# A change to a kernel

A Trainium2 kernel in raw Bass. Each change is traced through the code before it is run; then its result is given, and at the end why.

## The inputs

From the reference program:

~~~python
kernel_name = 'mk_cond_seq_d4_seqx_r4_98c09a'
~~~

The reference program's inputs, by name, type and shape:

~~~text
x: float32 [2, 1024, 256]
cond_1024: float32 [2, 256]
L0_cond_attention_weights: float32 [256, 16]
L0_cond_temperature: float32 [1, 1, 16]
L0_cond_values: float32 [256, 16, 64]
L0_cond_operator: float32 [1024, 256]
L0_cond_ff1: float32 [512, 256]
L0_cond_ff1_bias: float32 [1, 1, 256]
L0_cond_ff2: float32 [256, 256]
L0_cond_ff2_bias: float32 [1, 1, 256]
L0_cond_ln_gamma: float32 [256]
L0_cond_ln_beta: float32 [256]
L1_cond_norm1_w: float32 [256]
L1_cond_film1_w: float32 [256, 512]
L1_cond_film1_b: float32 [512]
L1_cond_q_w: float32 [256, 256]
L1_cond_q_b: float32 [256]
L1_cond_k_w: float32 [256, 256]
L1_cond_k_b: float32 [256]
L1_cond_v_w: float32 [256, 256]
L1_cond_v_b: float32 [256]
L1_cond_proj_w: float32 [256, 256]
L1_cond_proj_b: float32 [256]
L1_cond_norm2_w: float32 [256]
L1_cond_film2_w: float32 [256, 512]
L1_cond_film2_b: float32 [512]
L1_cond_mlp_w1: float32 [256, 1024]
L1_cond_mlp_b1: float32 [1024]
L1_cond_mlp_w2: float32 [1024, 256]
L1_cond_mlp_b2: float32 [256]
L2_cond_ln_g: float32 [256]
L2_cond_ln_b: float32 [256]
L2_cond_Wg: float32 [256, 256]
L2_cond_bg: float32 [256]
L2_cond_Wb: float32 [256, 256]
L2_cond_bb: float32 [256]
L2_cond_Wqkv: float32 [768, 256]
L2_cond_bqkv: float32 [768]
L2_cond_Wp: float32 [256, 256]
L2_cond_bp: float32 [256]
L2_cond_W1: float32 [1024, 256]
L2_cond_b1: float32 [1024]
L2_cond_W2: float32 [256, 1024]
L2_cond_b2: float32 [256]
L3_cond_W_ada: float32 [256, 256]
L3_cond_b_ada: float32 [256]
L3_cond_ln1_g: float32 [256]
L3_cond_ln1_b: float32 [256]
L3_cond_Wqkv: float32 [3072, 256]
L3_cond_qn_g: float32 [64]
L3_cond_qn_b: float32 [64]
L3_cond_kn_g: float32 [64]
L3_cond_kn_b: float32 [64]
L3_cond_Wout: float32 [256, 1024]
L3_cond_mlp_g: float32 [256]
L3_cond_mlp_b: float32 [256]
L3_cond_Wgate: float32 [8, 256]
L3_cond_fc1s: float32 [8, 1024, 256]
L3_cond_b1s: float32 [8, 1024]
L3_cond_fc2s: float32 [8, 256, 1024]
L3_cond_b2s: float32 [8, 256]
~~~

## The kernel

This version passes the check below. Parts that the changes do not touch are left out, as marked.

~~~python
from contextlib import ExitStack
import concourse.bass as bass
from concourse import mybir
F32 = mybir.dt.float32
BF16 = mybir.dt.bfloat16
F32R = mybir.dt.float32r
U32 = mybir.dt.uint32
I32 = mybir.dt.int32
ALU = mybir.AluOpType
ACT = mybir.ActivationFunctionType
AX = mybir.AxisListType
P = 128
B, S, D = 2, 1024, 256
T = B * S // P
TB = S // P
KF = D // P
C = 512
NC = B * S // C
TC = C // P
H = 16
# ... lines 21 to 23 left out
CT = CAP // P
class Semaphores:
    def __init__(self, nc):
        self.nc, self.held = nc, []
    def sem(self, name):
        self.held.append(self.nc.alloc_semaphore(name=name))
        return self.held[-1]
# ... lines 31 to 37 left out
    def __init__(self, nc, sems, name):
        self.nc, self.sems, self.name, self.ctx = nc, sems, name, ExitStack()
# ... lines 40 to 44 left out
    def sb(self, name, shape, dt=F32):
        return self.ctx.enter_context(self.nc.sbuf_tensor(f"{self.name}_{name}", shape, dt))
    def ps(self, name, shape=(P, C), dt=F32):
        return self.ctx.enter_context(self.nc.psum_tensor(f"{self.name}_{name}", list(shape), dt))
    def sem(self, name):
        return self.sems.sem(f"{self.name}_{name}")
# ... lines 51 to 54 left out
    def __init__(self, s, g, w, banks):
        self.g, self.w, self.banks, M = g, w, banks, self.M
        self.fw = [s.sb(f"film_w{i}", [P, KF, 2 * D]) for i in range(2)]
        self.fb = [s.sb(f"film_b{i}", [P, M]) for i in range(2)]
        self.nw = [s.sb(f"film_n{i}", [P, KF]) for i in range(2)]
        self.raw = s.sb("film_raw", [P, 2, M, B])
        self.loaded, self.summed, self.read, self.made = (s.sem(f"film_{n}") for n in ("loaded", "summed", "read", "made"))
    def sp_load(self, sp):
        w = self.w
        for kf in range(KF):
# ... lines 65 to 88 left out
                dve.tensor_scalar(g["gain"][:, i, k, :], raw[:, i, k, :], 1.0, nw[i][:, k:k + 1],
                                  ALU.add, ALU.mult).then_inc(self.made, 1)
                dve.tensor_copy(g["shift"][:, i, k, :], raw[:, i, KF + k, :]).then_inc(self.made, 1)
# ... lines 92 to 94 left out
    HD = 64
    def __init__(self, s, g, w2, w3, film, banks):
        self.g, self.w2, self.w3, self.film, self.banks = g, w2, w3, film, banks
# ... lines 98 to 107 left out
        self.steps = 0
    def sp_load(self, sp):
        g, w2, w3 = self.g, self.w2, self.w3
        for t_, src in ((self.wgT, w2["WgT"]), (self.wbT, w2["WbT"]), (self.waT, w3["WadaT"])):
            sp.dma_start(t_[:, :, :], src.rearrange("(k p) n -> p k n", p=P)).then_inc(self.loaded, 16)
        for t_, src in ((self.lg, w2["lng"]), (self.lb, w2["lnb"]), (self.bg, w2["bg"]), (self.bb, w2["bb"]),
                        (self.ba, w3["bada"]), (self.l1b, w3["l1b"]), (self.l1g, w3["l1g"])):
            sp.dma_start(t_[:, :], columns(src), allow_slow_non_contiguous=True).then_inc(self.loaded, 16)
        for t_, src in ((self.rlg, w2["lng"]), (self.rlb, w2["lnb"]), (self.rbg, w2["bg"]), (self.rbb, w2["bb"])):
# ... lines 117 to 121 left out
        for t_, src in ((g["mlpg"], w3["mlpg"]), (g["mlpb"], w3["mlpb"])):
# ... lines 123 to 152 left out
    def step(self, dve, ins):
        self.steps += 1
        ins.then_inc(self.step_, 1)
        dve.wait_ge(self.step_, self.steps)
# ... lines 157 to 167 left out
            self.step(dve, dve.tensor_scalar(g["shift3"][:, k, :], colb[:, (2 * KF + k) * B:(2 * KF + k + 1) * B],
                                             self.ba[:, k:k + 1], self.l1b[:, k:k + 1], ALU.add, ALU.add))
        dve.tensor_copy(g["gain3"][:, :, :], self.l1g[:, :].unsqueeze(2).broadcast_to([P, KF, B])).then_inc(self.read, 1)
# ... lines 171 to 190 left out
class CentredWeights:
    HD = 64
    NQ = 3 * H * 64
    def __init__(self, s, g, w):
        self.g, self.w = g, w
        self.raw = s.sb("centre_raw", [P, self.NQ])
        self.tree, self.mean = s.sb("centre_tree", [P, 2 * H, self.HD // 2]), s.sb("centre_mean", [P, 2 * H])
        self.sums = 0
        self.loaded, self.kept, self.totals, self.means, self.centred, self.rounded, self.rest = (
            s.sem(f"centre_{n}") for n in ("loaded", "kept", "totals", "means", "centred", "rounded", "rest"))
# ... lines 201 to 214 left out
        qk = self.raw[:, 0:2 * H * self.HD].rearrange("p (n d) -> p n d", d=self.HD)
        src, n = qk, self.HD // 2
# ... lines 217 to 233 left out
def layer0(nc, sems, g, x, w, w1, w2, w3, nt):
    EPS_ATT, EPS_LN = 1e-30, 1e-6
    FT = H * 64 // P
    with Stage(nc, sems, "l0") as s:
        X, xT = g["X"], g["xT"]
        aw = s.sb("aw", [P, KF, H])
        val = [s.sb(f"val_{n}", [P, KF, H * 64], F32R) for n in ("hi", "lo")]
        op = [s.sb(f"op_{n}", [P, FT, D], F32R) for n in ("hi", "lo")]
        ff1 = s.sb("ff1", [P, 2 * KF, D])
        ff1o = [s.sb(f"ff1o_{n}", [P, KF, D], F32R) for n in ("hi", "lo")]
        ff2 = s.sb("ff2", [P, KF, D])
        temp = s.sb("temp", [H, 1])
# ... lines 246 to 249 left out
        cp = [s.sb(f"csum_{n}", [P, KF, C], F32R) for n in ("hi", "lo")]
# ... lines 251 to 258 left out
        ap = [s.sb(f"aT_{n}", [P, 3, C], F32R) for n in ("hi", "lo")]
        oT = s.sb("oT", [P, KF, C])
        oTp = [s.sb(f"oT_{n}", [P, KF, C], F32R) for n in ("hi", "lo")]
# ... lines 262 to 264 left out
        st, mv, rstd = s.sb("st", [P, T, 6]), s.sb("mv", [P, T, 2]), s.sb("rstd", [P, T])
# ... lines 266 to 270 left out
        later = LaterGains(s, g, w2, w3, film, bank[6:8])
# ... lines 272 to 279 left out
        ahead, madei, xturned, xcopied, xcopied_a = (s.sem(n) for n in ("l1_weights", "ident_made", "x_turned", "x_copied", "x_copied_odd"))
        xloaded = [s.sem(f"x_loaded{c}") for c in range(NC)]
        scores = [bank[n] for n in (0, 1, 6, 7)]
        ident = g["ident"]
# ... lines 284 to 451 left out
            def score(c):
                pe.wait_ge(xcopied, c + 1)
                pe.wait_ge(xcopied_a, c + 1)
                for kf in range(KF):
                    mm = pe.matmul(scores[c][0:H, :], aw[:, kf, :], xT[:, kf, c * C:(c + 1) * C],
                                   start=kf == 0, stop=kf == KF - 1)
                mm.then_inc(atts, 1)
# ... lines 459 to 547 left out
        def _(dve):
            n_ch = [0]
            def step(ins):
                n_ch[0] += 1
                ins.then_inc(ch, 1)
                dve.wait_ge(ch, n_ch[0])
# ... lines 554 to 581 left out
            PIECES = 4
# ... lines 583 to 625 left out
            for c in range(NC):
# ... lines 627 to 661 left out
                for t in range(TC):
# ... lines 663 to 665 left out
                    to = X if c == NC - 1 else res
                    dve.tensor_tensor(to[:, tt, :], bank[4 + t // 2][:, (t % 2) * D:(t % 2 + 1) * D], res[:, tt, :],
# ... lines 668 to 678 stand in the diff
    OWN = 0
    def __init__(self, s, X, gain, shift, ident, banks, eps, mean=True, bufs=2, name="norm"):
        self.X, self.gain, self.shift, self.ident, self.banks = X, gain, shift, ident, banks
        self.eps, self.mean, self.bufs = eps, mean, bufs
        self.st, self.mv = s.sb(f"{name}_st", [P, T, 6]), s.sb(f"{name}_mv", [P, T, 2])
        self.rstd, self.sq = s.sb(f"{name}_rstd", [P, T]), s.sb(f"{name}_sq", [P, T])
        self.xn = s.sb(f"{name}_xn", [P, 2 * TC, D])
        self.out = s.sb(f"{name}_out", [P, bufs, KF, C])
        self.chain, self.inverse, self.root = s.sem(f"{name}_chain"), s.sem(f"{name}_inverse"), s.sem(f"{name}_root")
        self.normed, self.turned, self.ready = s.sem(f"{name}_normed"), s.sem(f"{name}_turned"), s.sem(f"{name}_ready")
        self.steps = 0
    def slot(self, c, t):
        return self.xn[:, (c % 2) * TC + t, :]
    def step(self, dve, ins):
        self.steps += 1
        ins.then_inc(self.chain, 1)
        dve.wait_ge(self.chain, self.steps)
    def dve_stats(self, dve, c):
        ts = slice(c * TC, (c + 1) * TC)
# ... lines 698 to 715 left out
    def act_root(self, act, c):
        act.wait_ge(self.inverse, c + 1 - self.OWN)
        ts = slice(c * TC, (c + 1) * TC)
        act.activation(self.rstd[:, ts], self.rstd[:, ts], ACT.Sqrt).then_inc(self.root, 1)
# ... lines 720 to 736 left out
        for kf in range(KF):
# ... lines 738 to 743 left out
        for kf in range(KF):
# ... lines 745 to 751 left out
    def __init__(self, sems, carry, X, eps, mean, name):
        self.X, self.eps, self.mean, self.bufs, self.steps = X, eps, mean, 2, 0
        at = self.SMALL
        self.xnA = carry[:, self.FIRST].rearrange("p (t d) -> p t d", d=D)
        self.st = carry[:, at:at + 6 * T].rearrange("p (t n) -> p t n", n=6)
        self.mv = carry[:, at + 6 * T:at + 8 * T].rearrange("p (t n) -> p t n", n=2)
        self.rstd, self.sq = carry[:, at + 8 * T:at + 9 * T], carry[:, at + 9 * T:at + 10 * T]
        self.chain, self.inverse, self.root, self.normed, self.turned, self.ready = (sems.sem(f"{name}_{n}") for n in (
            "chain", "inverse", "root", "normed", "turned", "ready"))
    def attach(self, s, gain, shift, ident, banks):
        self.gain, self.shift, self.ident, self.banks = gain, shift, ident, banks
        self.xnB = s.sb("norm_xn", [P, TC, D])
        self.out = s.sb("norm_out", [P, self.bufs, KF, C])
        return self
    def slot(self, c, t):
        return (self.xnB if c % 2 else self.xnA)[:, t, :]
# ... lines 768 to 772 left out
def layer1_qkv(nc, sems, g, w, norm):
    with Stage(nc, sems, "l1qkv") as s:
        full, vf = s.sb("qk", [P, 2 * KF, C]), s.sb("v", [P, TC, D])
        X = g["X"]
        wq, wk, wv = (g[f"l1_{n}"] for n in ("qw", "kw", "vw"))
        st, mv, rstd = s.sb("l0_st", [P, TC, 6]), s.sb("l0_mv", [P, TC, 2]), s.sb("l0_rstd", [P, TC])
# ... lines 779 to 782 left out
        nt = norm.attach(s, g["gain"][:, 0], g["shift"][:, 0], g["ident"], bank[0:2])
        chain0, inverse0, root0, gained0, done0 = (s.sem(f"l0_{n}") for n in ("chain", "inverse", "root", "gained", "done"))
        loaded, scaled, qks, qkc, vs, vc, qkh, qkl, vh, vl = (s.sem(n) for n in (
            "loaded", "bias_scaled", "qk_sum", "qk_copied", "v_sum", "v_copied", "qk_hi", "qk_lo", "v_hi", "v_lo"))
# ... lines 787 to 901 left out
        X, qp, kp, vp, ident = g["X"], g["qp"], g["kp"], g["vp"], g["ident"]
        wp, bp = s.sb("wp", [P, KF, D]), g["l1_bp"]
        prob = s.sb("prob", [P, 2, S])
        pT = [s.sb(f"pT_{n}", [P, 2, TB, C], F32R) for n in ("hi", "lo")]
        oT = g["l1_oT"]
        nmax, total, inv = (s.sb(n, [P, T]) for n in ("nmax", "total", "inv"))
        score = [s.ps(f"score{i}", (P, S)) for i in range(2)]
        ring = [s.ps(f"ring{i}") for i in range(2)]
        ob = [s.ps(f"out{i}") for i in range(KF)]
        (loaded, xbs, scores, maxes, exps, filled, his, emptied, outs, outc, inverse) = (s.sem(n) for n in (
            "loaded", "bias_added", "scores", "maxes", "exps", "ring_filled", "turned_hi", "ring_emptied", "out_sum",
            "out_copied", "inverse"))
        ahead = s.sem("mlp_weights")
# ... lines 915 to 1049 left out
def layer1_mlp(nc, sems, g, w, w2nd, norm, nxt):
    F = 4 * D // P
    with Stage(nc, sems, "l1mlp") as s:
        X = g["X"]
# ... lines 1054 to 1057 left out
        yp = [s.sb(f"y_{n}", [P, 2, F, C], F32R) for n in ("hi", "lo")]
        w1p = [s.sb(f"w1_{n}", [P, KF, 4 * D], F32R) for n in ("hi", "lo")]
        w2p = [s.sb(f"w2_{n}", [P, F, D], F32R) for n in ("hi", "lo")]
        xp = [s.sb(f"x_{n}", [P, 2, KF, C], F32R) for n in ("hi", "lo")]
        bank = [s.ps(f"bank{i}") for i in range(8)]
        nt = norm.attach(s, g["gain"][:, 1], g["shift"][:, 1], g["ident"], bank[0:2])
# ... lines 1064 to 1216 left out
    LAG = 3
    N = B * H
# ... lines 1219 to 1254 left out
        def store(n):
            sp.wait_ge(self.ocopied, n + 1)
            for c in range(2):
                sp.dma_start(self.out[n, :, c * C:(c + 1) * C],
                             self.osb[c * self.hd:(c + 1) * self.hd, n % 2, :]).then_inc(self.stored[n % 2], 16)
# ... lines 1260 to 1277 left out
        def score(g):
            n, t = divmod(g, TB)
            u = n % 2
            if t == 0:
                self.need(pe, self.loaded[u], (n // 2 + u) * 16 * self.LOADS)
            self.need(pe, self.exps, g - 1)
            for i, (x, y) in enumerate(PASSES):
                for c in range(2):
                    r = slice(c * self.hd, (c + 1) * self.hd)
                    mm = pe.matmul(self.score[t % 2][:, c * C:(c + 1) * C], self.Q[u][r, x, t * P:(t + 1) * P],
                                   self.K[u][r, y, :], start=i == 0, stop=i == 2)
            mm.then_inc(self.scores, 1)
# ... lines 1290 to 1373 left out
def load_pair(sp, tiles, parts, m, hd, loaded):
    (K, Q), (q, k) = tiles, parts
    for h in range(2):
        n, r = 2 * m + h, 64 * h
        sp.dma_start(Q[r:r + 2 * hd, :].bitcast(F32), q[n, :, :, :].rearrange("p d s -> (p d) s")).then_inc(loaded, 16)
        sp.dma_start(K[r + hd:r + 3 * hd, :].bitcast(F32), k[n, :, :, :].rearrange("p d s -> (p d) s")).then_inc(loaded, 16)
        sp.dma_start(Q[r + 2 * hd:r + 3 * hd, :].bitcast(F32), q[n, 0, :, :]).then_inc(loaded, 16)
        sp.dma_start(K[r:r + hd, :].bitcast(F32), k[n, 0, :, :]).then_inc(loaded, 16)
class NarrowPairs:
    LAG = 2
    N = B * H // 2
    SLOTS = 4
    EARLY = 2
    LOADS = 8
# ... lines 1388 to 1394 stand in the diff
        self.Q = self.Q + [s.sb("Q3", [P, S], F32R)]
        self.vs = s.sb("vs", [P, self.SLOTS, 2, TB, self.mw])
# ... lines 1397 to 1405 left out
        self.stored = [s.sem(f"stored{i}") for i in range(2)]
        (self.constants, self.staged, self.rowsums, self.maxes, self.high, self.split, self.turned, self.shifted,
         self.scores, self.exps, self.mixed, self.ocopied) = (s.sem(n) for n in (
# ... lines 1409 to 1414 stand in the diff
    def there(self, m):
# ... lines 1416 to 1421 stand in the diff
        def load(m):
            u = m % self.SLOTS
            self.need(sp, self.scores, 4 * TB * (m - self.SLOTS + 1))
            load_pair(sp, (self.K[u], self.Q[u]), (self.q, self.k), m, hd, self.loaded[u])
        def store(m):
            o = m % 2
            sp.wait_ge(self.ocopied, m + 1)
            for h in range(2):
                for c in range(2):
                    r = self.mw * (2 * h + c)
                    sp.dma_start(self.out[2 * m + h, :, c * C:(c + 1) * C], self.osb[r:r + hd, o, :]).then_inc(self.stored[o], 16)
            sp.dma_start(self.sums[2 * m:2 * m + 2, :].rearrange("a (c w) -> (a c) w", w=C),
                         self.osb[hd:P:self.mw, o, :]).then_inc(self.stored[o], 16)
        def place_shift(m):
            u = m % self.SLOTS
            sp.wait_ge(self.turned, m + 1)
            for h in range(2):
                for q in range(4):
# ... lines 1440 to 1445 stand in the diff
        for m in self.TURNS:
            if m == 3:
                self.side.sp_load(sp, 1)
                self.side.sp_load_rest(sp)
# ... lines 1450 to 1467 left out
        for u in range(2):
            sp.wait_ge(self.stored[u], 16 * self.STORES * self.N // 2)
    def pe_program(self, pe):
        def row(m, t, h, c):
            u, r = m % self.SLOTS, 64 * h
# ... lines 1473 to 1478 stand in the diff
            if c == 1:
                mm.then_inc(self.rowsums, 1)
        def ahead_of_scores(t, h, c):
# ... lines 1482 to 1491 stand in the diff
                      self.Q[u][r:r + self.SPLIT + 2, c * C:(c + 1) * C], start=True, stop=True).then_inc(self.scores, 1)
        def mix(m, k, part):
            g = TB * m + k
            if part == 0:
# ... lines 1496 to 1507 left out
        for m in self.TURNS:
            for k in range(TB):
                mr, tr = self.ahead(m, k)
                for phase in range(2):
                    for c in range(2):
# ... lines 1513 to 1530 stand in the diff
                mr, tr = self.ahead(m, k)
                if m == self.N - 3 and k == 2:
                    self.first.dve_inverse(dve, 0)
                if not self.there(mr):
# ... lines 1535 to 1540 left out
                if tr == TB - 1:
# ... lines 1542 to 1544 left out
                    parts = self.parts_nm[:, :].rearrange("p (h a t) -> p h a t", h=2, a=2)
# ... lines 1546 to 1551 left out
        temp = self.side.raw[:, 0:TC * D].rearrange("p (t d) -> p t d", d=D)
        temps = [lambda t: self.tokens.nt.slot(0, t), lambda t: temp[:, t, :]]
        for c in range(NC // B):
            self.first.dve_divide(dve, c)
        dve.wait_ge(self.first.xbs, T)
        for c in range(NC // B):
# ... lines 1558 to 1564 stand in the diff
    def act_program(self, act):
        def ocopy(m):
# ... lines 1567 to 1584 stand in the diff
    def pool_program(self, pool):
        for u in range(self.SLOTS):
            pool.memset(self.vs[:, u, :, :, :], 1.0 / self.vscale).then_inc(self.constants, 1)
        for m in range(self.N):
# ... lines 1589 to 1594 left out
            for h in range(2):
                ins = pool.tensor_copy(self.vs[:, m % self.SLOTS, h, :, 0:self.hd], self.V[:, 2 * m + h, :, :])
# ... lines 1597 to 1599 left out
def layer2_qkv(nc, sems, g, w, norm):
    HD = D // H
    with Stage(nc, sems, "l2qkv") as s:
        X, V, wT = g["X"], g["V2"], g["w2qkvT"]
        wv_ = wT[:, :].rearrange("p (k m c) -> p k c m", k=KF, c=3)
# ... lines 1605 to 1634 stand in the diff
            for u in range(NarrowPairs.SLOTS):
                for h in range(2):
                    pool.memset(g["l2K"][u][64 * h + 32:64 * h + 64, :].bitcast(F32), 1.0).then_inc(ones, 1)
                    pool.wait_ge(ones, 2 * u + h + 1)
        @block.scalar
        def _(act):
            nt.act_scale(act, 0)
            def qk(c):
# ... lines 1643 to 1682 left out
        def _(dve):
# ... lines 1684 to 1686 left out
            def split(c):
# ... lines 1688 to 1696 left out
                for t in range(TC):
                    dve.wait_ge(vs, c * 2 + t // 2 + 1)
                    dve.tensor_tensor(V[:, b * H:(b + 1) * H, (c * TC + t) % TB, :],
                                      bank[6 + t // 2][:, (t % 2) * D:(t % 2 + 1) * D].rearrange("p (h d) -> p h d", h=H),
                                      bv, ALU.add).then_inc(vc, 1)
            for c in range(NC):
# ... lines 1703 to 1711 stand in the diff
        def _(sp):
            heads.sp_program(sp)
# ... lines 1714 to 1725 left out
class HeadsToTokens:
    J = H * 64 // P
    PIECES, LOADS = J * D // C, 4
    def __init__(self, sems, g, out):
        self.out, self.raw, self.wT = out, g["o3T"], g["w3oT"]
        self.parts = [g["w3o_hi"], g["w3o_lo"]]
        self.loaded = [sems.sem(f"l3o_loaded{c}") for c in range(NC)]
        self.high, self.split = sems.sem("l3o_weights_hi"), sems.sem("l3o_weights_lo")
# ... lines 1734 to 1743 left out
def project_out(nc, sems, g, name, o):
    J, W = o.J, 32
# ... lines 1746 to 1849 left out
class ResultsL2:
    HD, J = D // H, KF
# ... lines 1852 to 1871 left out
    def pool_bias(self, pool):
        X = self.g["X"]
# ... lines 1874 to 1882 left out
    def dve_inverse(self, dve, b):
        sm = self.g["l2_sums"][:, b, :]
        dve.wait_ge(self.sl[b], 16)
        dve.reciprocal(sm, sm).then_inc(self.inverted[b], 1)
# ... lines 1887 to 1889 left out
    def sp_inverses(self, sp, b):
        sp.wait_ge(self.kept[b], 16)
        for c in range(b * NC // B, (b + 1) * NC // B):
# ... lines 1893 to 1895 left out
            for j in range(self.J):
                src = self.g["inverses"][b * H + j * n:b * H + (j + 1) * n, at:at + C]
                sp.dma_start(self.inv[:, c % (NC // B), j, :],
                             src.unsqueeze(1).broadcast_to([n, self.HD, C])).then_inc(self.inv_loaded[c], 16)
    def dve_divide(self, dve, c):
        dve.wait_ge(self.loaded[c], 16 * self.J)
        dve.wait_ge(self.inv_loaded[c], 16 * self.J)
        for j in range(self.J):
            o = self.piece(c, j)
            dve.tensor_tensor(o, o, self.inv[:, c % (NC // B), j, :], ALU.mult).then_inc(self.divided, 1)
# ... lines 1906 to 1912 stand in the diff
        self.rstd, self.var, self.tmp = (small[:, at + i * T:at + (i + 1) * T] for i in (8, 9, 10))
        self.outs, self.added, self.chain, self.inverse, self.root, self.scaled, self.shifted, self.done = (
            sems.sem(f"l2_{n}") for n in ("product", "added", "chain", "inverse", "root", "scaled", "shifted", "done"))
    def pe_out(self, pe, c, bank, t0, t1):
        J, wo = self.o.J, self.g["w2pT"]
        pe.wait_ge(self.o.divided, (c + 1) * J)
        for t in range(t0, t1):
            for jj in range(J):
                mm = pe.matmul(bank[:, t * D:(t + 1) * D], self.o.piece(c, jj)[:, t * P:(t + 1) * P],
                               wo[:, jj * D:(jj + 1) * D], start=jj == 0, stop=jj == J - 1)
            if t % 2 == 1:
                mm.then_inc(self.outs, 1)
    def step(self, dve, ins):
        self.steps += 1
        ins.then_inc(self.chain, 1)
        dve.wait_ge(self.chain, self.steps)
    def dve_residual(self, dve, c, bank):
        for t in range(TC):
            tt = c * TC + t
            dve.wait_ge(self.outs, tt // 2 + 1)
# ... lines 1933 to 1938 stand in the diff
        for i, t in enumerate(range(c * TC, (c + 1) * TC)):
            dve.wait_ge(self.chain, self.steps + i + 1)
# ... lines 1941 to 1956 stand in the diff
            dve.scalar_tensor_tensor(temp(t), self.X[:, tt, :], self.mv[:, tt, 0:1],
                                     self.g["rgain2"][:, tt // TB, :], ALU.subtract, ALU.mult).then_inc(self.scaled, 1)
    def pool_shift(self, pool, c):
        for t in range(c * TC, (c + 1) * TC):
# ... lines 1961 to 1985 stand in the diff
        b = c * C // S
        if c >= self.bufs:
            act.wait_ge(self.split, (c - self.bufs + 1) * KF)
# ... lines 1989 to 1993 left out
    def dve_split(self, dve, c):
        for kf in range(KF):
            dve.wait_ge(self.written, c * KF + kf + 1)
            dve.wait_ge(self.ready, c * KF + kf + 1)
            dve.tensor_tensor(self.parts[1][:, c % self.bufs, kf, :], self.out[:, c % self.bufs, kf, :],
                              self.parts[0][:, c % self.bufs, kf, :].bitcast(F32), ALU.subtract).then_inc(self.split, 1)
    def wait_split(self, eng, c):
# ... lines 2001 to 2019 stand in the diff
            "qk_sum", "qk_copied", "squared", "v_sum", "v_copied", "chain", "inverse", "root", "normed", "turned",
# ... lines 2021 to 2026 stand in the diff
            o.sp_results(sp, 1)
# ... lines 2028 to 2045 left out
        def _(pe):
            def turn(tt, i):
# ... lines 2048 to 2051 left out
                for j in range(8):
                    for h in range(2):
                        r = slice(h * P // 2, (h + 1) * P // 2)
                        mm = pe.transpose(tb[:, h * C + j * P // 2:h * C + (j + 1) * P // 2],
                                          xn[r, i * W + j * P:i * W + (j + 1) * P], ident[r, r])
                        if j == 7:
                            mm.then_inc(turned, 1)
# ... lines 2059 to 2065 stand in the diff
                    if tt >= 1 and half == 0:
                        if i < 2:
                            pe.wait_ge(squared, (tt - 1) * 2 + i + 1)
# ... lines 2069 to 2074 stand in the diff
                                           start=kf == 0 and p_ == 0, stop=kf == KF - 1 and p_ == 2)
                    if half:
# ... lines 2077 to 2094 left out
        def _(act):
# ... lines 2096 to 2101 left out
            for tt in range(T):
# ... lines 2103 to 2122 left out
                act.wait_ge(inverse, tt + 1)
                if tt == 0:
                    act.wait_ge(epsd, 1)
# ... lines 2126 to 2135 stand in the diff
        @block.vector
        def _(dve):
            n = [0]
            def step(ins):
                n[0] += 1
                ins.then_inc(ch, 1)
                dve.wait_ge(ch, n[0])
            def scaled(tt, i):
                dve.wait_ge(turned, 2 * (2 * tt + i + 1))
                if tt >= 1:
                    dve.wait_ge(los, 2 * (tt - 1) + i + 1)
# ... lines 2147 to 2157 stand in the diff
                    nt.dve_split(dve, LATER[tt])
                dve.wait_ge(squared, (tt + 1) * 2)
                dve.tensor_reduce(ss[:, u, :], sq[:, :].rearrange("p (n d) -> p n d", d=HD), AX.X, ALU.add).then_inc(inverse, 1)
                if tt >= 1:
                    scaled(tt - 1, 1)
                dve.wait_ge(root, tt + 1)
                step(dve.reciprocal(rstd[:, u, :], rstd[:, u, :]))
# ... lines 2165 to 2196 stand in the diff
                    pool.wait_ge(his, 2 * tt + i + 1)
                    pool.tensor_tensor(lo[:, i, :], full[:, i, :], hi[:, i, :].bitcast(F32), ALU.subtract).then_inc(los, 1)
class ExpertWeights:
    F = 4 * D // P
    QW = 4
    def __init__(self, nc, sems, sb, w):
        self.w = w
        F = self.F
        self.n1, self.n2 = sb("moe_n1", [P, 2, KF * 4 * D]), sb("moe_n2", [P, 2, F * D])
        self.w1T = [sb(f"moe_w1T_{n}", [P, 2, KF * 4 * D], F32R) for n in ("hi", "lo")]
        self.w2T = [sb(f"moe_w2T_{n}", [P, 2, F * D], F32R) for n in ("hi", "lo")]
        self.loaded = [[sems.sem(f"moe_w{m + 1}_loaded{i}") for i in range(2)] for m in range(2)]
        self.high = [sems.sem(f"moe_w{m + 1}_hi") for m in range(2)]
        self.split = [sems.sem(f"moe_w{m + 1}_lo") for m in range(2)]
# ... lines 2211 to 2230 left out
def layer3_experts(nc, sems, g, w, out, ew):
    VALS = 6
# ... lines 2233 to 2494 left out
            def step(ins):
                n[0] += 1
                ins.then_inc(ch, 1)
                dve.wait_ge(ch, n[0])
# ... lines 2499 to 2634 left out
def build(nc, d, out):
# ... lines 2636 to 2641 left out
    with ExitStack() as always:
        def sb(ctx, name, shape, dt=F32):
            g[name] = ctx.enter_context(nc.sbuf_tensor(name, shape, dt))
# ... lines 2645 to 2663 left out
        with ExitStack() as layer2:
# ... lines 2665 to 2689 left out
            with ExitStack() as weights3:
# ... lines 2691 to 2693 left out
                with Semaphores(nc) as sems:
                    with ExitStack() as qkv3:
                        sb(qkv3, "w3hi", [P, KF * 3 * H * 64], F32R)
                        sb(qkv3, "w3lo", [P, KF * 3 * H * 64], F32R)
                        with ExitStack() as c:
                            sb(c, "V2", [P, B * H, TB, D // H])
                            sb(c, "n4", [P, TC * D + 22 * T])
                            with ExitStack() as pairs:
# ... lines 2702 to 2704 left out
                                g["l2Q"] = [g["l2Q0"], g["l2Q1"], g["k3first"][:, :, :].rearrange("p a c -> p (a c)")]
                                layer2_qkv(nc, sems, g, w[2], norm3)
                                first = ResultsL2(sems, g, o2, w[2])
# ... lines 2708 to 2714 stand in the diff
                        sb(weights3, name, shape, dt)
                    o = HeadsToTokens(sems, g, o3)
                    heads_stage(nc, sems, g, "l3h", Heads, g["q3k3"], g["v3"], o3, 64, 1.0, lambda s: o,
# ... lines 2718 to 2739 left out
~~~

## The check

Each version is built for the chip and then run in the instruction-level simulator with its race detector on. The run must end, and the outputs must be finite and agree with the reference within bounds. A version can fail by a data race, a semaphore race, a deadlock, NaN or inf, wrong values, a read of memory that it has not written, or a refusal by the build. The simulator fills memory that was never written with NaN and refuses most reads of bytes that still belong to an earlier tile.

## Change 1, to the kernel above

~~~diff
--- before.py
+++ after.py
@@ -668,11 +668,11 @@
                                       ALU.add).then_inc(f2d, 1)
 def dve_inverse_root(dve, y, v, tmp, step, last):
     step(dve.tensor_scalar(y.bitcast(I32), v.bitcast(I32), -0.5, 1597463007.0, ALU.mult, ALU.add))
-    for i in range(4):
+    for i in range(3):
         step(dve.tensor_tensor(tmp, y, y, ALU.mult))
         step(dve.scalar_tensor_tensor(tmp, tmp, -0.5, v, ALU.mult, ALU.mult))
         ins = dve.scalar_tensor_tensor(y, tmp, 1.5, y, ALU.add, ALU.mult)
-        if i < 3:
+        if i < 2:
             step(ins)
     ins.then_inc(last, 1)
 class NormTurn:
@@ -1388,7 +1388,7 @@
     STORES = 5
     SPLIT = 48
     OUT = 5
-    def __init__(self, s, parts, V, out, ident, hd, vscale, tiles, pending):
+    def __init__(self, s, parts, V, out, ident, hd, vscale, tiles, pending, later):
         self.V, (self.out, self.sums), self.hd, self.vscale = V, out, hd, vscale
         self.mw = 32
         (self.K, self.Q), self.pending = tiles, pending
@@ -1409,6 +1409,7 @@
              "v_constants", "v_staged", "row_scores", "maxima", "maxima_hi", "maxima_lo", "maxima_turned",
              "shift_in_stack", "scores", "exps", "mixed", "out_copied"))
         self.q, self.k = parts
+        self.last_store, self.second_pair = later
     def need(self, eng, sem, value):
         if value > 0:
             eng.wait_ge(sem, value)
@@ -1416,6 +1417,8 @@
         return 0 <= m < self.N
     def ahead(self, m, k):
         return (m + 1, k + 4) if k < 4 else (m + 2, k - 4)
+    def part(self, mr, phase, i):
+        return (1 - phase, i, 2 * phase + i) if mr < self.N else (1 - i, phase, 2 * phase + i)
     TURNS = range(-2, B * H // 2 + 1)
     def sp_program(self, sp):
         hd = self.hd
@@ -1440,6 +1443,7 @@
                     r, row = 32 * q + h * 2 * TB, 64 * h + self.SPLIT
                     sp.dma_start(self.Q[u][row:row + 2, :].bitcast(F32).rearrange("a (t q w) -> a t q w", t=TB, q=4)[:, :, q, :],
                                  self.shift[r:r + 2 * TB, :]).then_inc(self.shifted, 16)
+        self.last_store(sp)
         for sem, value in self.pending:
             sp.wait_ge(sem, value)
         self.side.sp_load(sp, 0)
@@ -1473,6 +1477,8 @@
             if c == 0:
                 if t == 0:
                     self.need(pe, self.loaded[u], (m // self.SLOTS + (u >= self.EARLY)) * 16 * self.LOADS)
+                    if m == 1:
+                        pe.wait_ge(self.second_pair, 16 * self.LOADS)
                 self.need(pe, self.maxes, (TB * m + t) * 2 + h - 1)
             mm = pe.matmul(self.rowb[h][:, c * C:(c + 1) * C], self.Q[u][r:r + self.SPLIT, t * P:(t + 1) * P],
                            self.K[u][r:r + self.SPLIT, c * C:(c + 1) * C], start=True, stop=True)
@@ -1482,10 +1488,10 @@
             r = 64 * h
             pe.matmul(self.score[2 - 2 * h][:, :], self.Q[0][r:r + self.SPLIT, t * P:(t + 1) * P],
                       self.K[0][r:r + self.SPLIT, c * C:(c + 1) * C], start=True, stop=True)
-        def score(m, k, h, c):
+        def score(m, k, h, c, place):
             u, r = m % self.SLOTS, 64 * h
-            v = 4 * (TB * m + k) + 2 * (1 - h) + c
-            if k == 0 and h == 1 and c == 0:
+            v = 4 * (TB * m + k) + place
+            if k == 0 and place == 0:
                 pe.wait_ge(self.shifted, 8 * 16 * (m + 1))
             self.need(pe, self.exps, v - 2)
             pe.matmul(self.score[v % 3][:, :], self.K[u][r:r + self.SPLIT + 2, k * P:(k + 1) * P],
@@ -1513,18 +1519,19 @@
                         if self.there(mr):
                             row(mr, tr, phase, c)
                         if self.there(m):
-                            score(m, k, 1 - phase, c)
+                            score(m, k, *self.part(mr, phase, c))
                         elif m < 0 and self.there(mr):
                             ahead_of_scores(tr, 1 - phase, c)
                     mine, kk = (m, k - self.LAG) if k >= self.LAG else (m - 1, k - self.LAG + TB)
                     if self.there(mine) and (phase == 0 or 0 < kk < TB - 1):
                         mix(mine, kk, phase)
-                early = TB * (m - self.N + 2) + k - self.OUT
-                if 0 <= early < 4 * NC // B and early % 2 == 0:
-                    c, half = divmod(early // 2, 2)
-                    if half == 0:
-                        pe.wait_ge(self.maxes, 2 * TB * self.N)
-                    self.tokens.pe_out(pe, c, self.rowb[c], 2 * half, 2 * half + 2)
+                step = TB * (m - self.N + 2) + k - self.OUT
+                if step == 0:
+                    pe.wait_ge(self.maxes, 2 * TB * self.N)
+                if 0 <= step < 2:
+                    self.tokens.pe_out(pe, 0, self.rowb[0], 2 * step, 2 * step + 2)
+                elif 2 <= step < 6:
+                    self.tokens.pe_out(pe, 1, self.rowb[1], step - 2, step - 1)
     def dve_program(self, dve):
         for m in self.TURNS:
             for k in range(TB):
@@ -1558,7 +1565,7 @@
             self.tokens.dve_residual(dve, c, self.rowb[c])
             self.tokens.dve_stats(dve, c)
             self.tokens.dve_centre(dve, c, temps[c])
-            self.tokens.dve_finish(dve, c, temps[c])
+            self.tokens.dve_finish(dve, c, range(TC), temps[c])
             self.tokens.dve_normed_in(dve, c)
             if c == 0:
                 self.tokens.nt.dve_norm(dve, 0)
@@ -1567,18 +1574,22 @@
             act.wait_ge(self.mixed, TB * (m + 1))
             self.need(act, self.stored[m % 2], 16 * self.STORES * (m // 2))
             act.activation(self.osb[:, m % 2, :], self.ob[:, :], ACT.Copy).then_inc(self.ocopied, 1)
+        for sem, value in self.pending:
+            act.wait_ge(sem, value)
         for m in self.TURNS:
             for k in range(TB):
                 g = TB * m + k
-                for h in (1, 0):
-                    if h == 0 and k == self.LAG - 1 and self.there(m - 1):
+                mr, tr = self.ahead(m, k)
+                for phase in range(2):
+                    if phase == 1 and k == self.LAG - 1 and self.there(m - 1):
                         ocopy(m - 1)
                     if not self.there(m):
                         continue
-                    for c in range(2):
-                        v = 4 * g + 2 * (1 - h) + c
+                    for i in range(2):
+                        h, c, place = self.part(mr, phase, i)
+                        v = 4 * g + place
                         act.wait_ge(self.scores, v + 1)
-                        if h == 1 and c == 0:
+                        if place == 0:
                             self.need(act, self.mixed, g - 3)
                         act.activation(self.pT[:, g % 4, h, c * C:(c + 1) * C], self.score[v % 3][:, :],
                                        ACT.Exp).then_inc(self.exps, 1)
@@ -1605,30 +1616,35 @@
         bc, br = g["bc2"], g["br2"]
         full = s.sb("full", [P, 2, 4, C])
         hi, lo = s.sb("hi", [P, 2, 4, C], F32R), s.sb("lo", [P, 2, 4, C], F32R)
-        ones, early = s.sem("k_ones"), s.sem("first_pairs")
+        ones, early, second = s.sem("k_ones"), s.sem("first_pair"), s.sem("second_pair")
         bank = [s.ps(f"bank{i}") for i in range(8)]
         nt = norm.attach(s, g["gain2"], g["shift2"], g["ident"], bank[0:2])
         sums, fulls, his, los, stored, vs, vc = (s.sem(n) for n in (
             "qk_sum", "qk_full", "qk_hi", "qk_lo", "stored", "v_sum", "v_copied"))
+        def store(sp, c):
+            b, at = c * C // S, c * C % S
+            for n in range(4):
+                qk, m = divmod(n, KF)
+                for part, (src, made) in enumerate(((hi, his), (lo, los))):
+                    sp.wait_ge(made, c * 4 + n + 1)
+                    h0 = b * H + m * (P // HD)
+                    sp.dma_start(g["q2k2"][qk][h0:h0 + P // HD, part, :, at:at + C],
+                                 src[:, c % 2, n, :].bitcast(F32)).then_inc(stored, 16)
+        g["l2_last_store"] = lambda sp: store(sp, NC - 1)
+        g["l2_second_pair"] = second
         block = s.block()
         @block.sync
         def _(sp):
             for c in range(NC):
-                b, at = c * C // S, c * C % S
                 if c >= 2:
                     m = c - 2
                     sp.wait_ge(ones, 2 * (m + 1))
-                    load_pair(sp, (g["l2K"][m], g["l2Q"][m]), g["q2k2"], m, HD, early)
-                for n in range(4):
-                    qk, m = divmod(n, KF)
-                    for part, (src, made) in enumerate(((hi, his), (lo, los))):
-                        sp.wait_ge(made, c * 4 + n + 1)
-                        h0 = b * H + m * (P // HD)
-                        sp.dma_start(g["q2k2"][qk][h0:h0 + P // HD, part, :, at:at + C],
-                                     src[:, c % 2, n, :].bitcast(F32)).then_inc(stored, 16)
-                if c + 1 < NC:
+                    load_pair(sp, (g["l2K"][m], g["l2Q"][m]), g["q2k2"], m, HD, (early, second)[m])
+                if c < NC - 1:
+                    store(sp, c)
+                if c < NC // B:
                     sp.wait_ge(stored, (c + 1) * 8 * 16)
-            sp.wait_ge(early, 2 * 8 * 16)
+            sp.wait_ge(early, 8 * 16)
         g["l2_pending"] = [(stored, NC * 8 * 16)]
         @block.gpsimd
         def _(pool):
@@ -1703,9 +1719,9 @@
                 if c + 2 < NC:
                     nt.dve_norm(dve, c + 2)
                 split(c)
-def heads_stage(nc, sems, g, name, form, parts, V, out, hd, vscale, side, tiles, pending, first=None, tokens=None):
+def heads_stage(nc, sems, g, name, form, parts, V, out, hd, vscale, side, tiles, pending, first=None, tokens=None, later=()):
     with Stage(nc, sems, name) as s:
-        heads = form(s, parts, V, out, g["ident"], hd, vscale, tiles, pending)
+        heads = form(s, parts, V, out, g["ident"], hd, vscale, tiles, pending, *later)
         heads.side, heads.first, heads.tokens = side(s), first, tokens
         block = s.block()
         @block.sync
@@ -1906,7 +1922,8 @@
 class TokensL2:
     EPS, AT = 1e-5, TC * D + 11 * T
     def __init__(self, sems, g, o, nt):
-        self.g, self.o, self.nt, self.X, self.steps = g, o, nt, g["X"], 0
+        self.g, self.o, self.nt, self.X, self.steps, self.product_count, self.done_count = g, o, nt, g["X"], 0, 0, 0
+        self.products, self.done_pool = sems.sem("l2_products"), sems.sem("l2_done_by_pool")
         small, at = g["n4"], self.AT
         self.st = small[:, at:at + 6 * T].rearrange("p (t n) -> p t n", n=6)
         self.mv = small[:, at + 6 * T:at + 8 * T].rearrange("p (t n) -> p t n", n=2)
@@ -1933,6 +1950,9 @@
             dve.tensor_tensor(self.X[:, tt, :], bank[:, t * D:(t + 1) * D], self.X[:, tt, :], ALU.add).then_inc(self.added, 1)
     def dve_stats(self, dve, c):
         cs = slice(c * TC, (c + 1) * TC)
+        if c >= self.nt.OWN:
+            self.steps = dve_moments(dve, self.st, self.mv, self.X, c, self.chain, self.steps, self.inverse, self.added)
+            return
         for t in range(c * TC, (c + 1) * TC):
             dve.wait_ge(self.added, t + 1)
             dve.bn_stats(self.st[:, t, :], self.X[:, t, :]).then_inc(self.chain, 1)
@@ -1941,16 +1961,16 @@
             dve.bn_aggr(self.mv[:, t, :], self.st[:, t, :]).then_inc(self.chain, 1)
         self.steps += 2 * TC
         dve.wait_ge(self.chain, self.steps)
-        to = self.var if c < self.nt.OWN else self.rstd
-        self.step(dve, dve.tensor_scalar(to[:, cs], self.mv[:, cs, 1], self.EPS, None, ALU.add))
-        if c < self.nt.OWN:
-            dve_inverse_root(dve, self.rstd[:, cs], self.var[:, cs], self.tmp[:, cs], lambda ins: self.step(dve, ins), self.root)
-        else:
-            dve.reciprocal(self.rstd[:, cs], self.rstd[:, cs]).then_inc(self.inverse, 1)
+        self.step(dve, dve.tensor_scalar(self.var[:, cs], self.mv[:, cs, 1], self.EPS, None, ALU.add))
+        dve_inverse_root(dve, self.rstd[:, cs], self.var[:, cs], self.tmp[:, cs], lambda ins: self.step(dve, ins), self.root)
     def act_root(self, act, c):
         cs = slice(c * TC, (c + 1) * TC)
         act.wait_ge(self.inverse, c + 1 - self.nt.OWN)
-        act.activation(self.rstd[:, cs], self.rstd[:, cs], ACT.Sqrt).then_inc(self.root, 1)
+        act.activation(self.rstd[:, cs], self.mv[:, cs, 1], ACT.Sqrt, bias=self.nt.eps_tile[:, 0:1]).then_inc(self.root, 1)
+    def dve_inverse(self, dve, c):
+        cs = slice(c * TC, (c + 1) * TC)
+        dve.wait_ge(self.root, c + 1)
+        self.step(dve, dve.reciprocal(self.rstd[:, cs], self.rstd[:, cs]))
     def dve_centre(self, dve, c, temp):
         for t in range(TC):
             tt = c * TC + t
@@ -1961,25 +1981,66 @@
             pool.wait_ge(self.scaled, t + 1)
             pool.tensor_tensor(self.X[:, t, :], self.X[:, t, :], self.g["rshift2"][:, t // TB, :],
                                ALU.add).then_inc(self.shifted, 1)
-    def dve_finish(self, dve, c, temp):
+    def pool_finish(self, pool, c, ts, temp):
+        made = self.product_count
+        for t in ts:
+            pool.wait_ge(self.scaled, c * TC + t + 1)
+            pool.tensor_scalar(temp(t), temp(t), self.rstd[:, c * TC + t:c * TC + t + 1], 1.0,
+                               ALU.mult, ALU.mult).then_inc(self.products, 1)
+        self.product_count += len(ts)
+        for i, t in enumerate(ts):
+            tt = c * TC + t
+            pool.wait_ge(self.products, made + i + 1)
+            pool.wait_ge(self.shifted, tt + 1)
+            pool.tensor_tensor(self.X[:, tt, :], temp(t), self.X[:, tt, :], ALU.add).then_inc(self.done_pool, 1)
+    def dve_finish(self, dve, c, ts, temp):
         dve.wait_ge(self.root, c + 1)
-        for t in range(TC):
+        for t in ts:
             tt = c * TC + t
             dve.wait_ge(self.scaled, tt + 1)
             dve.wait_ge(self.shifted, tt + 1)
             dve.scalar_tensor_tensor(self.X[:, tt, :], temp(t), self.rstd[:, tt:tt + 1], self.X[:, tt, :],
                                      ALU.mult, ALU.add).then_inc(self.done, 1)
+            self.done_count += 1
     def dve_normed_in(self, dve, c):
-        dve.wait_ge(self.done, (c + 1) * TC)
+        dve.wait_ge(self.done, self.done_count)
+        if (c + 1) * TC > self.done_count:
+            dve.wait_ge(self.done_pool, (c + 1) * TC - self.done_count)
         self.nt.dve_stats(dve, c)
+def dve_moments(dve, st, mv, X, c, chain, steps, made, added=None):
+    ts = range(c * TC, (c + 1) * TC)
+    for t in ts:
+        if added is not None:
+            dve.wait_ge(added, t + 1)
+        dve.bn_stats(st[:, t, :], X[:, t, :]).then_inc(chain, 1)
+    for i, t in enumerate(ts):
+        dve.wait_ge(chain, steps + i + 1)
+        dve.bn_aggr(mv[:, t, :], st[:, t, :]).then_inc(made if i == TC - 1 else chain, 1)
+    return steps + 2 * TC - 1
 class NormTurnParts(CarriedNorm):
     SMALL, OWN = TC * D, 2
     def __init__(self, sems, carry, X, eps, mean, name):
         super().__init__(sems, carry, X, eps, mean, name)
         self.tmp = carry[:, self.SMALL + 10 * T:self.SMALL + 11 * T]
         self.written, self.split = sems.sem(f"{name}_written"), sems.sem(f"{name}_split")
-    def attach(self, s, gain, shift, ident, banks):
+    def dve_stats(self, dve, c):
+        if c < self.OWN:
+            super().dve_stats(dve, c)
+        else:
+            self.steps = dve_moments(dve, self.st, self.mv, self.X, c, self.chain, self.steps, self.inverse)
+    def act_root(self, act, c):
+        act.wait_ge(self.inverse, c + 1 - self.OWN)
+        ts = slice(c * TC, (c + 1) * TC)
+        act.activation(self.rstd[:, ts], self.mv[:, ts, 1], ACT.Sqrt, bias=self.eps_tile[:, 0:1]).then_inc(self.root, 1)
+    def dve_norm(self, dve, c):
+        if c >= self.OWN:
+            ts = slice(c * TC, (c + 1) * TC)
+            dve.wait_ge(self.root, c + 1)
+            self.step(dve, dve.reciprocal(self.rstd[:, ts], self.rstd[:, ts]))
+        super().dve_norm(dve, c)
+    def attach(self, s, gain, shift, ident, banks, eps_tile):
         super().attach(s, gain, shift, ident, banks)
+        self.eps_tile = eps_tile
         self.parts = [s.sb(f"norm_{n}", [P, self.bufs, KF, C], F32R) for n in ("hi", "lo")]
         return self
     def act_scale(self, act, c):
@@ -2001,19 +2062,19 @@
         eng.wait_ge(self.split, (c + 1) * KF)
 def layer3_qkv(nc, sems, g, w, o, l2, norm):
     HD, W = 64, H * 64
-    OUT, LATER = {1: 2, 5: 3}, {2: 1, 6: 2, 10: 3}
+    OUT, LATER = {1: 2, 5: 3}, {2: 1, 7: 2, 11: 3}
     with Stage(nc, sems, "l3qkv") as s:
         X, wp, ident = g["X"], (g["w3hi"], g["w3lo"]), g["ident"]
         tb = s.ps("turns", (P, W))
         sumb = [s.ps(f"{n}_sum", (P, W)) for n in ("q", "k", "v")]
-        nt = norm.attach(s, g["gain3"], g["shift3"], ident, [tb[:, kf * C:(kf + 1) * C] for kf in range(KF)])
+        heps = s.sb("head_eps", [P, 1])
+        nt = norm.attach(s, g["gain3"], g["shift3"], ident, [tb[:, kf * C:(kf + 1) * C] for kf in range(KF)], heps)
         qk = s.sb("qk", [P, 2, 2 * W])
         hi, lo = s.sb("hi", [P, 2, W], F32R), s.sb("lo", [P, 2, W], F32R)
         spare = g["V2"][:, :, :, :].rearrange("p n t d -> p (n t d)")
         vsb, sq = [s.sb("v", [P, W])[:, :], spare[:, 2 * W:3 * W]], spare[:, 0:2 * W]
         xn = s.sb("xn", [P, 2 * W])
         ss, rstd = s.sb("ss", [P, 2, 2 * H]), s.sb("rstd", [P, 2, 2 * H])
-        heps = s.sb("head_eps", [P, 1])
         full = s.sb("full", [P, 2, W])
         early = s.sem("first_head")
         (sums, copied, squared, vs, vc, ch, inverse, root, normed, turned, fulls, his, los) = (s.sem(n) for n in (
@@ -2021,6 +2082,8 @@
             "full", "hi", "lo"))
         epsd = s.sem("head_eps")
         stored, vstored = [s.sem(f"stored{i}") for i in range(2)], [s.sem(f"v_stored{i}") for i in range(2)]
+        def temp(c):
+            return lambda t: nt.slot(c, t)
         block = s.block()
         @block.sync
         def _(sp):
@@ -2059,7 +2122,7 @@
             nt.pe_turn(pe, 0)
             for tt in range(T):
                 c, t = divmod(tt, TC)
-                if t == 0:
+                if t == 0 and c > 0:
                     nt.wait_split(pe, c)
                 for j in range(6):
                     i, half = divmod(j, 2)
@@ -2069,6 +2132,8 @@
                         else:
                             pe.wait_ge(vc, tt)
                     for kf in range(KF):
+                        if tt == 0 and j == 0:
+                            pe.wait_ge(nt.split, kf + 1)
                         for p_, (x, y) in enumerate(PASSES):
                             mm = pe.matmul(sumb[i][:, half * C:(half + 1) * C], nt.parts[x][:, c % 2, kf, t * P:(t + 1) * P],
                                            wp[y][:, (kf * 6 + j) * C:(kf * 6 + j + 1) * C],
@@ -2126,10 +2191,10 @@
                 act.activation(rstd[:, tt % 2, :], ss[:, tt % 2, :], ACT.Sqrt, bias=heps[:, 0:1], scale=1.0 / HD).then_inc(root, 1)
                 if tt >= 1:
                     round_hi(tt - 1, 1)
-                if tt in OUT:
-                    l2.act_root(act, OUT[tt])
-                if tt - 3 in OUT:
-                    nt.act_root(act, OUT[tt - 3])
+                if tt - 1 in OUT:
+                    l2.act_root(act, OUT[tt - 1])
+                if tt - 4 in OUT:
+                    nt.act_root(act, OUT[tt - 4])
             for i in range(2):
                 round_hi(T - 1, i)
         g["l3_pending"] = [(stored[i], T * 32) for i in range(2)] + [(vstored[i], T // 2 * 16) for i in range(2)]
@@ -2147,11 +2212,11 @@
                 dve.tensor_scalar(full[:, i, :].rearrange("p (j h q) -> p j h q", j=8, h=2),
                                   tb[:, :].rearrange("p (h j q) -> p j h q", h=2, j=8), g["headln"][:, 2 * i:2 * i + 1],
                                   g["headln"][:, 2 * i + 1:2 * i + 2], ALU.mult, ALU.add).then_inc(fulls, 1)
-            def temp(c):
-                return lambda t: nt.slot(c, t)
             nt.dve_norm(dve, 1)
             o.dve_inverse(dve, 1)
             nt.dve_split(dve, 0)
+            for c in range(NC // B, NC):
+                o.dve_divide(dve, c)
             for tt in range(T):
                 u = tt % 2
                 if tt in LATER:
@@ -2165,32 +2230,30 @@
                 dve.tensor_tensor(xn[:, :].rearrange("p (n d) -> p n d", d=HD),
                                   qk[:, u, :].rearrange("p (n d) -> p n d", d=HD),
                                   rstd[:, u, :].unsqueeze(2).broadcast_to([P, 2 * H, HD]), ALU.mult).then_inc(normed, 1)
-                if tt == 0:
-                    o.dve_divide(dve, 2)
                 if tt + 1 in OUT:
                     l2.dve_residual(dve, OUT[tt + 1], sumb[2])
                 scaled(tt, 0)
-                if tt == 3:
-                    o.dve_divide(dve, 3)
                 for a, c in OUT.items():
-                    if tt == a - 1:
+                    if tt == a:
                         l2.dve_stats(dve, c)
-                    if tt == a:
+                    if tt == a + 1:
                         dve.wait_ge(nt.turned, (c - 1) * KF)
+                        l2.dve_inverse(dve, c)
                         l2.dve_centre(dve, c, temp(c))
-                    if tt == a + 1:
-                        l2.dve_finish(dve, c, temp(c))
                     if tt == a + 2:
+                        l2.dve_finish(dve, c, range(0, TC // 2), temp(c))
+                    if tt == a + 3:
                         l2.dve_normed_in(dve, c)
-                    if tt == a + 3:
+                    if tt == a + 4:
                         nt.dve_norm(dve, c)
             scaled(T - 1, 1)
         @block.gpsimd
         def _(pool):
             pool.memset(heps[:, :], 1e-5).then_inc(epsd, 1)
             for tt in range(T):
-                if tt - 1 in OUT:
-                    l2.pool_shift(pool, OUT[tt - 1])
+                if tt - 2 in OUT:
+                    l2.pool_shift(pool, OUT[tt - 2])
+                    l2.pool_finish(pool, OUT[tt - 2], range(TC // 2, TC), temp(OUT[tt - 2]))
                 for i in range(2):
                     if tt >= 1:
                         pool.wait_ge(stored[i], tt * 32)
@@ -2708,7 +2771,8 @@
                                 norm4 = NormTurnParts(sems, g["n4"], g["X"], 1e-5, True, "l3qkv_norm")
                                 tokens = TokensL2(sems, g, first, norm4)
                                 heads_stage(nc, sems, g, "l2h", NarrowPairs, g["q2k2"], g["V2"], o2, D // H, D ** -0.5,
-                                            lambda s: CentredWeights(s, g, w[3]), (g["l2K"], g["l2Q"]), g["l2_pending"], first, tokens)
+                                            lambda s: CentredWeights(s, g, w[3]), (g["l2K"], g["l2Q"]), g["l2_pending"], first, tokens,
+                                            ((g["l2_last_store"], g["l2_second_pair"]),))
                             layer3_qkv(nc, sems, g, w[3], first, tokens, norm4)
                     for name, shape, dt in (("o3T", [P, 2, H * 64 // P, C], F32), ("w3o_hi", [P, H * 64 // P * D], F32R),
                                             ("w3o_lo", [P, H * 64 // P * D], F32R)):
~~~

### Trace

1. The hunks, in order.
- `dve_inverse_root`: 4 Newton trips become 3, with the `step` guard moved to `i < 2`.
- `NarrowPairs`: new argument `later`; `part()` gives (h, c, place); SP runs `last_store` first; PE waits `second_pair` for m = 1; `score` and ACT use `place`; `pe_out` is rescheduled; ACT waits `pending`.
- `layer2_qkv`: the c = 3 store becomes a closure over `hi`/`lo`; semaphore `second`; the `stored` wait is kept for c < 2 only.
- `heads_stage`: `later` is passed through.
- `TokensL2`/`NormTurnParts`: `dve_moments`, Sqrt with bias, reciprocal afterwards, `pool_finish`, counts `products` and `done_pool`.
- `layer3_qkv`: `heps` is allocated earlier, `LATER` is {2:1, 7:2, 11:3}, later slots for ACT, DVE and Pool, both divides before the loop, a split wait per kf.

2. Newton. A bit-trick guess is about 3.4% off; each trip roughly gives 1.5e², so 1.7e-3, 4.7e-6, then below fp32 rounding. Trips 0 and 1 step and trip 2 increments `last`, so three trips are enough.

3. Arguments. `later=((store, sem),)` unpacks with `*later` into one tuple, which `self.last_store, self.second_pair = later` splits. `Heads` gets `()`. Both g entries are set in `layer2_qkv`, which runs before the call.

4. SP in l2qkv. c = 0: store, wait 128. c = 1: store, wait 256. c = 2: load pair 0 on `early`, store c = 2. c = 3: load pair 1 on `second`. Pairs 0 and 1 read batch 0, complete at 256. Could c = 3 overwrite `hi` slot 1 early? Its previous reader is the c = 1 store, covered by 256. `early` gets 8 × 16 = 128, which is waited.

5. Is pair 1 read before it lands? The first row of m = 1 is at turn −1, k = 4 (mr = 1, tr = 0), and there PE waits `second_pair` for 16·8 = 128. Scores of m = 1 follow on PE. `place_shift` writes rows 64h+48 and 49; the Q loads write rows 64h to 64h+47, disjoint.

6. Are `hi`/`lo` overwritten before the late stores read them? The stage that owns them has closed, so l2h tiles may lie there. The old code already left c = 3 (slot 1) in flight across that boundary; now slot 0 (c = 2) is in flight too. In the printed order `full` takes the first 16 KiB, so `hi` slot 0 is at 16–24 KiB and `lo` slot 0 at 32–40 KiB. In l2h, `Q3` takes 0–4 and `vs` 4–12 KiB, both over `full`, so Pool's early memsets miss. `pT` and `osb` are written by ACT, now after `act.wait_ge(sem, value)` at 512. SP's side loads follow the same wait. The remaining small tiles, which DVE may write early, are allocated in left-out lines; nothing printed puts them on slot 0. This stays a residual risk.

7. Can the ACT wait hang? SP issues the last store first, waiting only `his`/`los` up to 16 from a finished stage. 4 × 128 = 512 arrives without ACT.

8. `part`. For mr < 16: (1−phase, i, 2·phase+i), the old order. For mr ≥ 16 (m = 14, k ≥ 4, and m = 15): (1−i, phase, 2·phase+i). PE and ACT both take mr from `ahead(m, k)`, so bank v%3 and the pT target agree. Does `mix` see all four exps of its g? It lags 2: score v = 4(g+2) has already needed exps 4g+6, past 4g+4. The tail g = 126 is covered by v = 511 needing 509 ≥ 508. For g = 127 only part 0 runs, which must cover all four; its wait is left out.

9. `pe_out`. Step 0 is m = 14, k = 5; steps 0 and 1 do chunk 0's four tiles; steps 2 to 5 do chunk 1 one tile each. `outs` reaches 1, 2, 3, 4, incremented on odd t, when a rowb bank is finished. rowb[1] is used from m = 14, k = 7, earlier than before; `maxes` ≥ 256 at step 0 covers both row buffers. Could waiting for `divided` there hang? DVE's last row maximum belongs to m = 14, k = 3, so DVE can leave its loop; `sp_inverses` loads both chunks of b in one loop.

10. `dve_moments`: four stats and three aggr increment `chain`, the last aggr `made`; steps + 7 agrees. `inverse` becomes 1 for c = 2 and 2 for c = 3, matching c + 1 − OWN. ACT writes sqrt(mv + 1e-5), with `heps` set behind `epsd` at tt = 0; both EPS are 1e-5. `dve_inverse` waits `root`, then steps.

11. `pool_finish` after the reciprocal? Reciprocal, `chain` wait, centre, `scaled`, Pool's wait: ordered. Operands are SBUF fp32, with no PSUM. `products` runs to 2, then 4. DVE `done` is 4, 8, 10, 12; `done_pool` waits are 2 and 4 for c = 2, 3. X is ordered by `shifted`.

12. Slot reuse: temp(2) is `xnA`, behind `nt.turned` ≥ 2; temp(3) is `xnB`, behind ≥ 4. `nt.dve_norm(c)` rewrites the slot at a+4, after `done_pool` at a+3.

13. Schedule for a = 1: residual at DVE 0, stats 1, inverse and centre 2, half finish 3, moments 4, norm 5. ACT's l2 root is at 2 and nt root at 5, each placed after `round_hi(tt-1, 1)`, whose fulls DVE writes earlier in that same trip. Pool's shift is at trip 3, after lo(2,1), which needs `scaled(2,1)`, early in DVE trip 3. No cycle. For a = 5: norm at 9, split at 11, PE needs it at 12. Chunk 2: norm 5, split 7, PE 8.

14. Divides before the loop: `divided` reaches 8. Loads and inverse slots 0/1 differ by c; in heads both chunks were likewise divided together. PE at tt = 0 waits split 1 then 2 per kf; each split increment follows its `ready` wait, so hi is covered as well.

15. Weighing: no certain fault appears. The riskiest new access is the late read of `hi`/`lo`, closed for ACT and SP by the `pending` waits, with an unseen layout for the small DVE tiles as the leftover. The forecast is a pass, with a data race as the next possibility.

Verdict before the run: it passes the check (chance of passing: 74 in 100).

### Result

The version passed the check. It also gave the right result on a Trainium2 chip.

## Why change 1 passed

A near version failed with a semaphore race:

~~~text
SemaphoreRace: DVE (I-5031) waits for semaphore $124 l2qkv_stored >= 128, which can be met by SP (I-4678) (incremented it to 16), SP (I-4680) (incremented it to 32), SP (I-4682) (incremented it to 48), SP (I-4684) (incremented it to 64), SP (I-4686) (incremented it to 80), SP (I-4688) (incremented it to 96), SP (I-4690) (incremented it to 112), SP (I-4692) (incremented it to 128) and also by SP (I-4694) (incremented it to 144), SP (I-4696) (incremented it to 160), SP (I-4698) (incremented it to 176), SP (I-4700) (incremented it to 192), SP (I-4702) (incremented it to 208), SP (I-4704) (incremented it to 224), SP (I-4706) (incremented it to 240), SP (I-4708) (incremented it to 256): on hardwa [cut]
~~~

From that version to this one:

~~~diff
--- before.py
+++ after.py
@@ -1479,5 +1479,5 @@
                     self.need(pe, self.loaded[u], (m // self.SLOTS + (u >= self.EARLY)) * 16 * self.LOADS)
                     if m == 1:
-                        pe.wait_ge(self.second_pair, 2 * 16 * self.LOADS)
+                        pe.wait_ge(self.second_pair, 16 * self.LOADS)
                 self.need(pe, self.maxes, (TB * m + t) * 2 + h - 1)
             mm = pe.matmul(self.rowb[h][:, c * C:(c + 1) * C], self.Q[u][r:r + self.SPLIT, t * P:(t + 1) * P],
@@ -1617,5 +1617,5 @@
         full = s.sb("full", [P, 2, 4, C])
         hi, lo = s.sb("hi", [P, 2, 4, C], F32R), s.sb("lo", [P, 2, 4, C], F32R)
-        ones, early = s.sem("k_ones"), s.sem("first_pairs")
+        ones, early, second = s.sem("k_ones"), s.sem("first_pair"), s.sem("second_pair")
         bank = [s.ps(f"bank{i}") for i in range(8)]
         nt = norm.attach(s, g["gain2"], g["shift2"], g["ident"], bank[0:2])
@@ -1632,5 +1632,5 @@
                                  src[:, c % 2, n, :].bitcast(F32)).then_inc(stored, 16)
         g["l2_last_store"] = lambda sp: store(sp, NC - 1)
-        g["l2_second_pair"] = early
+        g["l2_second_pair"] = second
         block = s.block()
         @block.sync
@@ -1640,8 +1640,8 @@
                     m = c - 2
                     sp.wait_ge(ones, 2 * (m + 1))
-                    load_pair(sp, (g["l2K"][m], g["l2Q"][m]), g["q2k2"], m, HD, early)
+                    load_pair(sp, (g["l2K"][m], g["l2Q"][m]), g["q2k2"], m, HD, (early, second)[m])
                 if c < NC - 1:
                     store(sp, c)
-                if c + 1 == NC // B:
+                if c < NC // B:
                     sp.wait_ge(stored, (c + 1) * 8 * 16)
             sp.wait_ge(early, 8 * 16)
~~~

The place that could most easily have broken is the thinned set of `stored` waits in `layer2_qkv`. Each `store` issues 8 DMAs of 16, so a chunk adds 128. DVE waits for 128. That wait is in left-out lines and likely guards the reuse of `hi`/`lo` slot 0 by chunk 2.

The passing version keeps `if c < NC // B:` with `sp.wait_ge(stored, (c + 1) * 8 * 16)`. SP waits 128 before issuing chunk 1 and 256 before chunk 2, so only chunk 0 can bring the count to 128.

The near version had `if c + 1 == NC // B:`, which waits only at c = 1. Both stores were then in flight. The message lists eight SP increments up to 128 (I-4678 to I-4692) and eight more up to 256 (I-4694 to I-4708), so early completions of chunk 1 could stand in for late ones of chunk 0.

The message supplies the rule; the Trainium skill's DMA page agrees: two DMAs in flight sharing a semaphore can let a wait pass before the first has landed.

The same hunk gives the pairs separate semaphores through `(early, second)[m]`. With one, `sp.wait_ge(early, 8 * 16)` could mix the pairs likewise; no message reports that. The near version on a chip: not run.

The trace in hindsight. Step 4 decided it: it recounted "wait 128" and "wait 256" correctly, and those are the waits that hold. It used them only for landing and slot reuse, never asking whether two stores could meet one threshold, so the real risk was closed by the right line without being named.

Step 2 has one loose figure: "4.7e-6", where its own 1.5e² from 3.4% gives about 4.5e-6. The conclusion stands. 

Step 6 rested on a guessed stage base and left-out tiles, and step 8 on the left-out `mix` wait. The clean check settles both doubts for the simulator; the right chip result shows no harm there.

To carry over. When a change removes or delays waits between DMA batches that share one semaphore, check for every threshold waited on by any engine that the next batch cannot be issued before that threshold is reached.
